# A change to a kernel

A Trainium2 kernel in Tile for eight cores. Each change is traced through the code before it is run; then its result is given, and at the end why.

## The reference

~~~python
import numpy as np
import jax
import jax.numpy as jnp
def _softmax(x, axis=-1):
    return jax.nn.softmax(x, axis=axis)
def _gelu(x):
    return jax.nn.gelu(x, approximate=True)
def _silu(x):
    return jax.nn.silu(x)
def _sigmoid(x):
    return jax.nn.sigmoid(x)
def _layernorm(x, axis=-1, eps=1e-05):
    m = jnp.mean(x, axis=axis, keepdims=True)
    v = jnp.var(x, axis=axis, keepdims=True)
    return (x - m) / jnp.sqrt(v + eps)
def _scatter_add(tgt, idx, src, axis=0):
    return tgt.at[idx].add(src)
def _segment_sum(src, seg, n):
    return jax.ops.segment_sum(src, seg, n)
kernel_name = 'mk_prb_d1_jaxref_r4_178fbd'
def setup_float32(seed: int=0):
    np.random.seed(seed)
    _w = jnp.asarray
    def _L0_attn_setup():
        import jax, jax.numpy as jnp
        import numpy as np
        B, T, DM = (4, 512, 256)
        H, DK, DV = (16, 64, 64)
        key = jax.random.key(0)
        ks = jax.random.split(key, 6)
        s = 0.02
        x = jax.random.normal(ks[0], (B, T, DM), dtype=jnp.float32)
        Wq = jax.random.normal(ks[1], (H, DM, DK), dtype=jnp.float32) * s
        Wk = jax.random.normal(ks[2], (H, DM, DK), dtype=jnp.float32) * s
        Wv = jax.random.normal(ks[3], (H, DM, DV), dtype=jnp.float32) * s
        Wo = jax.random.normal(ks[4], (H * DV, DM), dtype=jnp.float32) * s
        bo = jnp.zeros((DM,), dtype=jnp.float32)
        return {'x': x, 'Wq': Wq, 'Wk': Wk, 'Wv': Wv, 'Wo': Wo, 'bo': bo}
    _L0_attn_in = _L0_attn_setup()
    def _L0_ffn_setup():
        import jax, jax.numpy as jnp
        import numpy as np
        B, S, D = (2, 512, 256)
        I = 128
        E = 16
        TOP_K = 2
        def _mlp(x, wg, wu, wd):
            return jnp.einsum('bsi,id->bsd', jax.nn.silu(x @ wg) * (x @ wu), wd)
        key = jax.random.key(0)
        ks = jax.random.split(key, 10)
        sc_d = 1.0 / np.sqrt(D)
        sc_i = 1.0 / np.sqrt(I)
        return {'x': jax.random.normal(ks[0], (B, S, D), dtype=jnp.float32), 'gate_w': jax.random.normal(ks[1], (D, E), dtype=jnp.float32) * sc_d, 'gate_b': jnp.zeros((E,), dtype=jnp.float32), 'shared_wg': jax.random.normal(ks[2], (D, I), dtype=jnp.float32) * sc_d, 'shared_wu': jax.random.normal(ks[3], (D, I), dtype=jnp.float32) * sc_d, 'shared_wd': jax.random.normal(ks[4], (I, D), dtype=jnp.float32) * sc_i, 'experts_wg': jax.random.normal(ks[5], (E, D, I), dtype=jnp.float32) * sc_d, 'experts_wu': jax.random.normal(ks[6], (E, D, I), dtype=jnp.float32) * sc_d, 'experts_wd': jax.random.normal(ks[7], (E, I, D), dtype=jnp.float32) * sc_i}
    _L0_ffn_in = _L0_ffn_setup()
    _d = {'L0_attn_x': _L0_attn_in['x'], 'L0_attn_Wq': _L0_attn_in['Wq'], 'L0_attn_Wk': _L0_attn_in['Wk'], 'L0_attn_Wv': _L0_attn_in['Wv'], 'L0_attn_Wo': _L0_attn_in['Wo'], 'L0_attn_bo': _L0_attn_in['bo'], 'L0_ffn_gate_w': _L0_ffn_in['gate_w'], 'L0_ffn_gate_b': _L0_ffn_in['gate_b'], 'L0_ffn_shared_wg': _L0_ffn_in['shared_wg'], 'L0_ffn_shared_wu': _L0_ffn_in['shared_wu'], 'L0_ffn_shared_wd': _L0_ffn_in['shared_wd'], 'L0_ffn_experts_wg': _L0_ffn_in['experts_wg'], 'L0_ffn_experts_wu': _L0_ffn_in['experts_wu'], 'L0_ffn_experts_wd': _L0_ffn_in['experts_wd']}
    _x0 = _d['L0_attn_x']
    _d['L0_attn_x'] = jax.random.normal(jax.random.fold_in(jax.random.key(0), 1), (16, 512, 256), dtype=_x0.dtype)
    del _x0
    return _d
def reference_float32(L0_attn_x, L0_attn_Wq, L0_attn_Wk, L0_attn_Wv, L0_attn_Wo, L0_attn_bo, L0_ffn_gate_w, L0_ffn_gate_b, L0_ffn_shared_wg, L0_ffn_shared_wu, L0_ffn_shared_wd, L0_ffn_experts_wg, L0_ffn_experts_wu, L0_ffn_experts_wd):
    def _L0_attn_ref(x, Wq, Wk, Wv, Wo, bo):
        import jax, jax.numpy as jnp
        import numpy as np
        B, T, DM = (4, 512, 256)
        H, DK, DV = (16, 64, 64)
        Bx, Tx, _ = x.shape
        q = jnp.einsum('btd,hdk->bhtk', x, Wq)
        k = jnp.einsum('btd,hdk->bhtk', x, Wk)
        v = jnp.einsum('btd,hdv->bhtv', x, Wv)
        scale = k.shape[-1] ** (-0.5)
        wei = jnp.einsum('bhqk,bhsk->bhqs', q, k) * scale
        causal = jnp.tril(jnp.ones((Tx, Tx), dtype=bool))
        wei = jnp.where(causal, wei, -jnp.inf)
        wei = jax.nn.softmax(wei, axis=-1)
        out = jnp.einsum('bhqs,bhsv->bhqv', wei, v)
        out = out.transpose(0, 2, 1, 3).reshape(Bx, Tx, -1)
        out = out @ Wo + bo
        return out
    def _L0_ffn_ref(x, gate_w, gate_b, shared_wg, shared_wu, shared_wd, experts_wg, experts_wu, experts_wd):
        import jax, jax.numpy as jnp
        import numpy as np
        B, S, D = (2, 512, 256)
        I = 128
        E = 16
        TOP_K = 2
        def _mlp(x, wg, wu, wd):
            return jnp.einsum('bsi,id->bsd', jax.nn.silu(x @ wg) * (x @ wu), wd)
        router_logits = jax.nn.sigmoid(x @ gate_w + gate_b)
        expert_values, expert_indices = jax.lax.top_k(router_logits, k=TOP_K)
        expert_values = expert_values / jnp.sum(expert_values, axis=-1, keepdims=True)
        hg = jnp.einsum('bsd,edi->bsei', x, experts_wg)
        hu = jnp.einsum('bsd,edi->bsei', x, experts_wu)
        all_outputs = jnp.einsum('bsei,eid->bsed', jax.nn.silu(hg) * hu, experts_wd)
        selected = jnp.take_along_axis(all_outputs, expert_indices[..., None], axis=2)
        expert_weighted = jnp.sum(expert_values[..., None] * selected, axis=2)
        return x + _mlp(x, shared_wg, shared_wu, shared_wd) + expert_weighted
    x = L0_attn_x
    xn = _layernorm(x, axis=-1)
    x = x + _L0_attn_ref(xn, L0_attn_Wq, L0_attn_Wk, L0_attn_Wv, L0_attn_Wo, L0_attn_bo) + _L0_ffn_ref(xn, L0_ffn_gate_w, L0_ffn_gate_b, L0_ffn_shared_wg, L0_ffn_shared_wu, L0_ffn_shared_wd, L0_ffn_experts_wg, L0_ffn_experts_wu, L0_ffn_experts_wd)
    return x
_drawn_inputs = setup_float32
def setup_float32(seed=0):
    import zlib
    import numpy as np
    out = dict(_drawn_inputs(seed))
    spreads = {'L0_attn_bo': (0.0, 0.379), 'L0_ffn_gate_b': (0.0, 0.1)}
    factors = {'L0_attn_Wq': 8.0, 'L0_attn_Wk': 8.0, 'L0_attn_Wv': 5.061, 'L0_attn_Wo': 5.084}
    for name, (base, spread) in spreads.items():
        noise = np.random.default_rng([zlib.crc32(name.encode()), seed]).standard_normal(out[name].shape)
        drawn = base * np.exp(spread * noise) if base else spread * noise
        out[name] = jnp.asarray(drawn.astype(out[name].dtype))
    for name, factor in factors.items():
        out[name] = (out[name] * factor).astype(out[name].dtype)
    return out
def setup_inputs():
    return {k: jnp.asarray(v).astype(jnp.bfloat16) for k, v in setup_float32(0).items()}
def reference(**inputs):
    out = reference_float32(**{k: v.astype(jnp.float32) for k, v in inputs.items()})
    return jax.tree.map(lambda v: v.astype(jnp.bfloat16), out)
~~~

## The kernel

This version passes the check below.

~~~python
import contextlib
from concourse import bass, mybir
from concourse.libnrt import (
    PhysicalAddress,
    get_dma_mask_from_physical,
    logical_to_physical_core_id,
)
BF = mybir.dt.bfloat16
F32 = mybir.dt.float32
U32 = mybir.dt.uint32
I32 = mybir.dt.int32
ACTF = mybir.ActivationFunctionType
ALU = mybir.AluOpType
AX = mybir.AxisListType
ET = mybir.EngineType
_SH = ("core_a", "core_b", "hbm")
def input_shard_spec():
    return {"L0_attn_x": (_SH, None, None)}
def _mask_from(src_logical, dst_logical, node):
    s = logical_to_physical_core_id(src_logical, node, trn_type="TRN2")
    d = logical_to_physical_core_id(dst_logical, node, trn_type="TRN2")
    return get_dma_mask_from_physical(s, d), d
def kernel(tc, ins, outs):
    nc = tc.nc
    x_d = ins["L0_attn_x"]
    out_d = outs[0]
    pid = nc.sync.partition_id()
    NT = 8
    D = 256
    H = 16
    DK = 64
    E = 16
    I = 128
    NLOAD = 1
    RLO, RHI = 0.5, 1e25
    NM = 32
    PIECES = ((0, 2), (2, 2), (4, 1), (5, 1), (6, 1), (7, 1))
    with contextlib.ExitStack() as ctx:
        ent = ctx.enter_context
        const = ent(tc.sbuf_pool(name="const", bufs=1))
        big = ent(tc.sbuf_pool(name="big", bufs=1))
        wk = ent(tc.sbuf_pool(name="wk", bufs=2))
        ptp = ent(tc.sbuf_pool(name="ptp", bufs=4))
        ps_g = ent(tc.psum_pool(name="ps_g", bufs=8))
        scr_x = tc.dram_tile([NM * 128, D], BF, name="scr_x")
        scr_y = tc.dram_tile([NM * 128, D], BF, name="scr_y")
        x_sb = big.tile([128, NT, D], BF, name="x_sb")
        for b, j0, n in ((0, 0, 2), (0, 2, 2), (1, 0, 4)):
            nc.sync.dma_start(
                out=x_sb[:, 4 * b + j0 : 4 * b + j0 + n, :],
                in_=x_d[b, j0 * 128 : (j0 + n) * 128, :].rearrange("(j p) d -> p j d", p=128),
            )
        wq = big.tile([128, 2, H, DK], BF, name="wq")
        wkk = big.tile([128, 2, H, DK], BF, name="wkk")
        wv = big.tile([128, H, 2, DK], BF, name="wv")
        def wload(wt, nm, h0, h1):
            src = ins["L0_attn_" + nm][h0:h1, :, :].rearrange("h (p c) k -> p h c k", p=128)
            if nm == "Wv":
                nc.sync.dma_start(out=wt[:, h0:h1], in_=src)
            else:
                for c in range(2):
                    nc.sync.dma_start(out=wt[:, c, h0:h1], in_=src[:, :, c])
        wload(wkk, "Wk", 0, 8)
        wload(wq, "Wq", 0, 8)
        gw = const.tile([128, 2, E], BF, name="gw")
        nc.sync.dma_start(out=gw[:], in_=ins["L0_ffn_gate_w"][:, :].rearrange("(p c) e -> p c e", p=128))
        gb = const.tile([128, E], BF, name="gb")
        nc.sync.dma_start(out=gb[:], in_=ins["L0_ffn_gate_b"][None, :].to_broadcast([128, E]))
        wload(wv, "Wv", 0, 8)
        wload(wv, "Wv", 8, 16)
        wload(wkk, "Wk", 8, 16)
        wload(wq, "Wq", 8, 16)
        bo = const.tile([128, D], BF, name="bo")
        nc.sync.dma_start(out=bo[:], in_=ins["L0_attn_bo"][None, :].to_broadcast([128, D]))
        zt = const.tile([128, 2048], BF, name="zt")
        nc.vector.memset(zt[:], 0.0)
        for g in range(4):
            nc.sync.dma_start(out=scr_x[g * 1024 : (g + 1) * 1024, :].rearrange("(p j) d -> p (j d)", p=128), in_=zt[:])
        wg = big.tile([128, E + 1, 2, I], BF, name="wg")
        wu = big.tile([128, E + 1, 2, I], BF, name="wu")
        wd = big.tile([128, E + 1, D], BF, name="wd")
        for h in range(2):
            es = slice(8 * h, 8 * h + 8)
            nc.sync.dma_start(out=wg[:, es], in_=ins["L0_ffn_experts_wg"][es, :, :].rearrange("e (p c) i -> p e c i", p=128))
            nc.sync.dma_start(out=wu[:, es], in_=ins["L0_ffn_experts_wu"][es, :, :].rearrange("e (p c) i -> p e c i", p=128))
        nc.sync.dma_start(out=wg[:, E], in_=ins["L0_ffn_shared_wg"][:, :].rearrange("(p c) i -> p c i", p=128))
        nc.sync.dma_start(out=wu[:, E], in_=ins["L0_ffn_shared_wu"][:, :].rearrange("(p c) i -> p c i", p=128))
        nc.sync.dma_start(out=wd[:, E], in_=ins["L0_ffn_shared_wd"][:, :])
        nc.sync.dma_start(out=wd[:, 0:E], in_=ins["L0_ffn_experts_wd"][:, :, :].rearrange("e i d -> i e d"))
        wo = big.tile([128, 8, D], BF, name="wo")
        nc.sync.dma_start(out=wo[:], in_=ins["L0_attn_Wo"][:, :].rearrange("(c p) d -> p c d", p=128))
        warm = const.tile([128, 1], F32, name="warm")
        nc.vector.memset(warm[:], 1.0)
        epst = const.tile([128, 1], F32, name="epst")
        nc.vector.memset(epst[:], 1e-5)
        nc.scalar.activation(warm[:], warm[:], ACTF.Sqrt)
        ident = const.tile([128, 128], BF, name="ident")
        nc.gpsimd.memset(ident[:], 0.0)
        nc.gpsimd.affine_select(out=ident[:], in_=ident[:], compare_op=ALU.not_equal, fill=1.0, base=0, pattern=[[-1, 128]], channel_multiplier=1)
        iota16 = const.tile([128, E], F32, name="iota16")
        nc.gpsimd.iota(iota16[:], pattern=[[1, E]], base=0, channel_multiplier=0, allow_small_or_imprecise_dtypes=True)
        kthr = const.tile([128, 8], F32, name="kthr")
        nc.gpsimd.iota(kthr[:], pattern=[[128, 8]], base=0, channel_multiplier=0, allow_small_or_imprecise_dtypes=True)
        iotam = const.tile([128, 1], F32, name="iotam")
        nc.gpsimd.iota(iotam[:], pattern=[[0, 1]], base=0, channel_multiplier=1, allow_small_or_imprecise_dtypes=True)
        ones = const.tile([128, 128], BF, name="ones")
        nc.gpsimd.memset(ones[:], 1.0)
        onef = const.tile([128, E], F32, name="onef")
        nc.gpsimd.memset(onef[:], 1.0)
        tri = const.tile([128, 2, 128], BF, name="tri")
        nc.gpsimd.memset(tri[:], 1.0)
        nc.gpsimd.affine_select(out=tri[:], in_=tri[:], compare_op=ALU.is_ge, fill=0.0, base=0, pattern=[[0, 2], [1, 128]], channel_multiplier=-1)
        ltri = const.tile([128, 128], BF, name="ltri")
        nc.gpsimd.affine_select(out=ltri[:], in_=ones[:], compare_op=ALU.is_gt, fill=0.0, base=0, pattern=[[1, 128]], channel_multiplier=-1)
        vx = big.tile([128, NT, H, DK + 1], BF, name="vx")
        nc.gpsimd.memset(vx[:, :, :, DK : DK + 1], 1.0)
        for _ in range(52):
            wp = ps_g.tile([128, 128], F32, name="wp", tag="g")
            nc.tensor.matmul(wp[:], ident[:], ident[:])
        st = const.tile([128, NT, 6], F32, name="st")
        mv = const.tile([128, NT, 2], F32, name="mv")
        rstd = const.tile([128, NT], F32, name="rstd")
        xn = big.tile([128, NT, D], BF, name="xn")
        xnT = big.tile([128, 2, NT * 128], BF, name="xnT")
        def ln(b, after=None):
            for t in range(4 * b, 4 * b + 4):
                nc.vector.bn_stats(st[:, t, :], x_sb[:, t, :])
                nc.vector.bn_aggr(mv[:, t, :], st[:, t, :])
            sl = slice(4 * b, 4 * b + 4)
            nc.scalar.activation(rstd[:, sl], mv[:, sl, 1], ACTF.Sqrt, bias=epst[:])
            nc.vector.reciprocal(rstd[:, sl], rstd[:, sl])
            with tc.issue_after(after) if after else contextlib.nullcontext():
                for t in range(4 * b, 4 * b + 4):
                    nc.vector.tensor_scalar(xn[:, t, :], x_sb[:, t, :], mv[:, t, 0:1], rstd[:, t : t + 1], ALU.subtract, ALU.mult)
        def xnt(b):
            made = []
            for c in range(2):
                tp = ps_g.tile([128, 512], BF, name="tp", tag="g")
                for j in range(4):
                    nc.tensor.transpose(tp[:, j * 128 : (j + 1) * 128], xn[:, 4 * b + j, c::2], ident[:])
                if b or c:
                    made.append(nc.scalar.copy(xnT[:, c, b * 512 : (b + 1) * 512], tp[:]))
                else:
                    made.append(nc.vector.tensor_copy(xnT[:, c, b * 512 : (b + 1) * 512], tp[:]))
            return made
        res = big.tile([128, NT, D], F32, name="res")
        def resid(t):
            nc.gpsimd.tensor_tensor(res[:, t, :], x_sb[:, t, :], xn[:, t, :], ALU.add)
            nc.gpsimd.tensor_tensor(res[:, t, :], res[:, t, :], bo[:], ALU.add)
        sg = const.tile([128, NT, E], F32, name="sg")
        mx = const.tile([128, NT, 8], F32, name="mx")
        ix = const.tile([128, NT, 8], U32, name="ix")
        ixf = const.tile([128, 2, NT], F32, name="ixf")
        sm = const.tile([128, NT], F32, name="sm")
        wtop = const.tile([128, NT, 2], F32, name="wtop")
        oh = const.tile([128, 2, NT, E], F32, name="oh")
        mm = const.tile([128, NT, E], BF, name="mm")
        ce = const.tile([128, E, 8], F32, name="ce")
        cnt = const.tile([128, E], F32, name="cnt")
        endc = const.tile([128, E], F32, name="endc")
        posb = const.tile([128, NT, E], F32, name="posb")
        slf = const.tile([128, 2, NT], F32, name="slf")
        slot = const.tile([128, 2, NT], U32, name="slot")
        te = const.tile([NM, E], F32, name="te")
        tef = const.tile([NM, 1], F32, name="tef")
        teb = const.tile([NM, 1], BF, name="teb")
        tei = const.tile([1, NM], I32, name="tei")
        def router():
            lg = ps_g.tile([128, NT, E], F32, name="lg", tag="g")
            for t in range(NT):
                for c in range(2):
                    nc.tensor.matmul(lg[:, t, :], xnT[:, c, t * 128 : (t + 1) * 128], gw[:, c, :], start=(c == 0), stop=(c == 1))
            nc.vector.tensor_tensor(sg[:], lg[:], gb[:].unsqueeze(1).to_broadcast([128, NT, E]), ALU.add)
            nc.scalar.activation(sg[:], sg[:], ACTF.Exp, scale=-1.0)
            nc.vector.tensor_scalar(sg[:], sg[:], -1.0, -1.0, ALU.mult, ALU.add)
            for t in range(NT):
                nc.vector.max(mx[:, t, :], sg[:, t, :])
                nc.vector.max_index(ix[:, t, :], mx[:, t, :], sg[:, t, :])
            nc.vector.tensor_copy(ixf[:].rearrange("p k t -> p t k"), ix[:, :, 0:2])
            nc.vector.reciprocal(wtop[:], mx[:, :, 0:2])
            nc.vector.tensor_tensor(sm[:], wtop[:, :, 0], wtop[:, :, 1], ALU.add)
            nc.vector.reciprocal(sm[:], sm[:])
            nc.vector.tensor_tensor(wtop[:], wtop[:], sm[:].unsqueeze(2).to_broadcast([128, NT, 2]), ALU.mult)
            nc.vector.tensor_tensor(
                oh[:].rearrange("p k t e -> p (k t) e"),
                iota16[:].unsqueeze(1).to_broadcast([128, 2 * NT, E]),
                ixf[:].rearrange("p k t -> p (k t)").unsqueeze(2).to_broadcast([128, 2 * NT, E]),
                ALU.is_equal,
            )
            nc.vector.tensor_tensor(mm[:], oh[:, 0], oh[:, 1], ALU.add)
        def slots():
            rk = ps_g.tile([128, NT + 1, E], F32, name="rk", tag="g")
            for t in range(NT):
                for u in range(t):
                    nc.tensor.matmul(rk[:, t, :], ones[:], mm[:, u, :], start=(u == 0), stop=False)
                nc.tensor.matmul(rk[:, t, :], ltri[:], mm[:, t, :], start=(t == 0), stop=True)
            for u in range(NT):
                nc.tensor.matmul(rk[:, NT, :], ones[:], mm[:, u, :], start=(u == 0), stop=(u == NT - 1))
            nc.vector.tensor_tensor(ce[:], rk[:, NT, :].unsqueeze(2).to_broadcast([128, E, 8]), kthr[:].unsqueeze(1).to_broadcast([128, E, 8]), ALU.is_gt)
            nc.vector.tensor_reduce(cnt[:], ce[:], axis=AX.X, op=ALU.add)
            nc.vector.tensor_tensor_scan(endc[:], onef[:], cnt[:], 0.0, ALU.mult, ALU.add)
            nc.vector.tensor_tensor(cnt[:], endc[:], cnt[:], ALU.subtract)
            nc.vector.scalar_tensor_tensor(posb[:], cnt[:].unsqueeze(1).to_broadcast([128, NT, E]), 128.0, rk[:, 0:NT, :], ALU.mult, ALU.add)
            nc.vector.tensor_tensor(oh[:], oh[:], posb[:].unsqueeze(1).to_broadcast([128, 2, NT, E]), ALU.mult)
            nc.vector.tensor_reduce(slf[:], oh[:], axis=AX.X, op=ALU.add)
            nc.vector.tensor_copy(slot[:], slf[:])
            nc.vector.tensor_scalar(te[:], endc[0:NM, :], iotam[0:NM, 0:1], None, ALU.is_le)
            nc.vector.tensor_reduce(tef[:], te[:], axis=AX.X, op=ALU.add)
            nc.vector.tensor_copy(teb[:], tef[:])
        def tile_experts():
            tp = ps_g.tile([1, NM], F32, name="tep", tag="g")
            nc.tensor.matmul(tp[:], teb[:], ident[0:NM, 0:NM])
            nc.vector.tensor_scalar(tei[:], tp[:], float(E - 1), float(2 * I), ALU.min, ALU.mult)
        prev = []
        def scatter(t):
            for k in range(2):
                i = nc.gpsimd.indirect_dma_start(
                    out=scr_x[:, :],
                    out_offset=bass.IndirectOffsetOnAxis(ap=slot[:, k, t : t + 1], axis=0),
                    in_=xn[:, t, :],
                    in_offset=None,
                )
                for q in prev:
                    tc.declare_no_dep(i.ins, q.ins, reason="rows of two scatters are distinct slots")
                prev.append(i)
        ctxT = big.tile([128, 8, NT * 128], BF, name="ctxT")
        gath = [big.tile([128, 8, n, D], BF, name=f"gath{k}") for k, (t0, n) in enumerate(PIECES)]
        def mine(t):
            for k, (t0, n) in enumerate(PIECES):
                if t0 <= t < t0 + n:
                    return gath[k][:, 0, t - t0, :]
        def vproj(b, j, hf):
            t = 4 * b + j
            vp = ps_g.tile([128, 512], F32, name="vp", tag="g")
            for c in range(2):
                nc.tensor.matmul(vp[:], xnT[:, c, t * 128 : (t + 1) * 128], wv[:, hf * 8 : hf * 8 + 8, c, :], start=(c == 0), stop=(c == 1))
            nc.scalar.copy(vx[:, t, hf * 8 : hf * 8 + 8, 0:DK], vp[:].rearrange("p (h k) -> p h k", k=DK))
        def qkproj(b, qd, k, kT, qT):
            bs = slice(b * 512, (b + 1) * 512)
            p = 2 * qd + k
            for dst, w in ((kT, wkk), (qT, wq)):
                pp = ps_g.tile([128, 512], F32, name="pp", tag="g")
                for c in range(2):
                    nc.tensor.matmul(pp[:], w[:, c, 2 * p : 2 * p + 2, :], xnT[:, c, bs], start=(c == 0), stop=(c == 1))
                if (dst is kT and (qd < 2 if b == 0 else True)) or (b == 0 and qd == 0 and k):
                    nc.scalar.copy(dst[:, k, :], pp[:])
                else:
                    nc.vector.tensor_copy(dst[:, k, :], pp[:])
        def scores(kT, qT, k, i, out_ap_of, q0):
            for hh in range(2):
                pr = slice(64 * hh, 64 * hh + 64)
                nc.tensor.matmul(out_ap_of(hh), kT[pr, k, i * 128 : (i + 1) * 128], qT[pr, k, q0:512])
        def mask(pt, o, on_dve):
            blk = pt[:, :, o : o + 128]
            if on_dve:
                nc.vector.tensor_tensor(blk, blk, tri[:], ALU.mult)
            else:
                nc.gpsimd.affine_select(out=blk, in_=blk, compare_op=ALU.is_ge, fill=0.0, base=0, pattern=[[0, 2], [1, 128]], channel_multiplier=-1)
        def sc_ab(kT, qT, k, pts, on_dve):
            sA = [ps_g.tile([128, 512], F32, name=f"sA{hh}", tag="g") for hh in range(2)]
            scores(kT, qT, k, 0, lambda hh: sA[hh][:], 0)
            sB = [ps_g.tile([128, 512], F32, name=f"sB{hh}", tag="g") for hh in range(2)]
            scores(kT, qT, k, 1, lambda hh: sB[hh][:, 0:384], 128)
            scores(kT, qT, k, 3, lambda hh: sB[hh][:, 384:512], 384)
            pA = ptp.tile([128, 2, 512], BF, name="pA")
            for hh in range(2):
                nc.scalar.activation(pA[:, hh, :], sA[hh][:], ACTF.Exp, scale=0.125)
            mask(pA, 0, on_dve)
            pB = ptp.tile([128, 2, 512], BF, name="pB")
            for hh in range(2):
                nc.scalar.activation(pB[:, hh, :], sB[hh][:], ACTF.Exp, scale=0.125)
            for o in (0, 384):
                mask(pB, o, on_dve)
            pts[k, 0] = (pA, 0)
            pts[k, 1] = (pB, -128)
            pts[k, 3] = (pB, 0)
        def sc_c(kT, qT, pts, on_dve):
            sC = [ps_g.tile([128, 512], F32, name=f"sC{hh}", tag="g") for hh in range(2)]
            for k in range(2):
                scores(kT, qT, k, 2, lambda hh: sC[hh][:, k * 256 : k * 256 + 256], 256)
            pC = ptp.tile([128, 2, 512], BF, name="pC")
            for hh in range(2):
                nc.scalar.activation(pC[:, hh, :], sC[hh][:], ACTF.Exp, scale=0.125)
            for o in (0, 256):
                mask(pC, o, on_dve)
            pts[0, 2] = (pC, -256)
            pts[1, 2] = (pC, 0)
        rcall = const.tile([128, 8, 4, 4], F32, name="rcall")
        def pv(b, qd, pts, j, cs):
            rc = rcall[:, 4 * b + qd, j, :]
            cp = ps_g.tile([128, 4, DK + 1], F32, name="cp", tag="g")
            for k in range(2):
                for hh in range(2):
                    for i in range(j + 1):
                        pt, off = pts[k, i]
                        nc.tensor.matmul(
                            cp[:, 2 * k + hh, :],
                            pt[:, hh, off + j * 128 : off + (j + 1) * 128],
                            vx[:, 4 * b + i, 2 * (2 * qd + k) + hh, :],
                            start=(i == 0),
                            stop=(i == j),
                        )
            nc.vector.reciprocal(rc, cp[:, :, DK])
            return nc.vector.tensor_tensor(cs[:, j], cp[:, :, 0:DK], rc.unsqueeze(2).to_broadcast([128, 4, DK]), ALU.mult)
        def ctrans_j(b, qd, cs, j):
            t = 4 * b + j
            ct = ps_g.tile([128, 2, 128], BF, name="ctj", tag="g")
            for k in range(2):
                nc.tensor.transpose(ct[:, k, :], cs[:, j, 2 * k : 2 * k + 2, :], ident[:])
            nc.vector.tensor_copy(ctxT[:, 2 * qd : 2 * qd + 2, t * 128 : (t + 1) * 128], ct[:])
        def ctrans(b, qd, cs):
            ct = ps_g.tile([128, 2, 4, 128], BF, name="ct", tag="g")
            for k in range(2):
                for j in range(4):
                    nc.tensor.transpose(ct[:, k, j, :], cs[:, j, 2 * k : 2 * k + 2, :], ident[:])
            nc.vector.tensor_copy(ctxT[:, 2 * qd : 2 * qd + 2, b * 512 : (b + 1) * 512], ct[:].rearrange("p k j q -> p k (j q)"))
        hTs = big.tile([128, NT * 128], BF, name="hTs")
        def glu(gp, up, dst, n):
            th = wk.tile([128, n], F32, name=f"th{n}")
            nc.scalar.activation(th[:], gp, ACTF.Tanh, scale=0.5)
            hg = wk.tile([128, n], F32, name=f"hg{n}")
            nc.vector.scalar_tensor_tensor(hg[:], th[:], 1.0, gp, ALU.add, ALU.mult)
            nc.vector.scalar_tensor_tensor(dst, hg[:], 0.5, up, ALU.mult, ALU.mult)
        def shared(b):
            bs = slice(b * 512, (b + 1) * 512)
            for h in range(2):
                hs = slice(b * 512 + h * 256, b * 512 + h * 256 + 256)
                gu = ps_g.tile([128, 2, 256], F32, name="gu", tag="g")
                for w, k in ((wg, 0), (wu, 1)):
                    for c in range(2):
                        nc.tensor.matmul(gu[:, k, :], w[:, E, c, :], xnT[:, c, hs], start=(c == 0), stop=(c == 1))
                glu(gu[:, 0, :], gu[:, 1, :], hTs[:, hs], 256)
        evs = []
        def load_experts():
            for h in range(NLOAD):
                n = NM // NLOAD
                _, vals = nc.values_load_multi_w_load_instructions(
                    tei[0:1, h * n : (h + 1) * n], engines=[ET.PE], min_val=0, max_val=(E - 1) * 2 * I,
                    skip_runtime_bounds_check_because="a count clamped to 15, times 256, when written",
                )
                evs.extend(vals)
        def moe_steps(g):
            st = {}
            def load():
                xe = wk.tile([128, 4, D], BF, name="xe", bufs=3)
                nc.sync.dma_start(out=xe[:], in_=scr_x[g * 512 : (g + 1) * 512, :].rearrange("(j p) d -> p j d", p=128))
                tp = ps_g.tile([128, 2, 512], BF, name="xt", tag="g")
                for c in range(2):
                    for j in range(4):
                        nc.tensor.transpose(tp[:, c, j * 128 : (j + 1) * 128], xe[:, j, c::2], ident[:])
                xeT = wk.tile([128, 2, 512], BF, name="xeT")
                nc.vector.tensor_copy(xeT[:], tp[:])
                st["xeT"] = xeT
            def gate(m):
                xeT = st["xeT"]
                gu = ps_g.tile([128, 2, 2 * I], F32, name="gu", tag="g")
                for w, k in ((wg, 0), (wu, 1)):
                    wf = w[:, :, :, :].rearrange("p e c i -> p (e c i)")
                    for u in range(2):
                        j = 2 * m + u
                        for c in range(2):
                            nc.tensor.matmul(gu[:, k, u * I : (u + 1) * I], wf[:, bass.ds(evs[4 * g + j] + c * I, I)], xeT[:, c, j * I : (j + 1) * I], start=(c == 0), stop=(c == 1))
                hT = wk.tile([128, 2 * I], BF, name="hT", bufs=6)
                glu(gu[:, 0, :], gu[:, 1, :], hT[:], 2 * I)
                st["hT", m] = hT
            def down(m):
                if m == 0:
                    ysb = wk.tile([128, 4, D], BF, name="ysb")
                    st["ysb"] = ysb
                ysb = st["ysb"]
                wdf = wd[:, :, :].rearrange("p e d -> p (e d)")
                yp = ps_g.tile([128, 2, D], F32, name="yp", tag="g")
                for u in range(2):
                    nc.tensor.matmul(yp[:, u, :], st["hT", m][:, u * I : (u + 1) * I], wdf[:, bass.ds(evs[4 * g + 2 * m + u], D)])
                nc.scalar.copy(ysb[:, 2 * m : 2 * m + 2, :], yp[:])
                if m == 1:
                    nc.sync.dma_start(out=scr_y[g * 512 : (g + 1) * 512, :].rearrange("(j p) d -> p j d", p=128), in_=ysb[:])
            return {"L": load, "G0": lambda: gate(0), "G1": lambda: gate(1), "D0": lambda: down(0), "D1": lambda: down(1)}
        ygs = {}
        def combine(t):
            yg = wk.tile([128, 2, D], BF, name="yg", bufs=8)
            ygs[t] = yg
            for k in range(2):
                nc.gpsimd.indirect_dma_start(
                    out=yg[:, k, :],
                    out_offset=None,
                    in_=scr_y[:, :],
                    in_offset=bass.IndirectOffsetOnAxis(ap=slot[:, k, t : t + 1], axis=0),
                )
        def weigh(t, after):
            with tc.issue_after(after):
                for k in range(2):
                    nc.vector.scalar_tensor_tensor(res[:, t, :], ygs[t][:, k, :], wtop[:, t, k : k + 1], res[:, t, :], ALU.mult, ALU.add)
        def outp(t):
            ts = slice(t * 128, (t + 1) * 128)
            op = ps_g.tile([128, D], F32, name="op", tag="g")
            nc.tensor.matmul(op[:], hTs[:, ts], wd[:, E, :], start=True, stop=False)
            for p in range(8):
                nc.tensor.matmul(op[:], ctxT[:, p, ts], wo[:, p, :], start=False, stop=(p == 7))
            nc.vector.tensor_tensor(mine(t), op[:], res[:, t, :], ALU.add)
        ops = {}
        def outp_a(t):
            ts = slice(t * 128, (t + 1) * 128)
            op = ps_g.tile([128, D], F32, name="opp", tag="g")
            ops[t] = op[:]
            nc.tensor.matmul(ops[t], hTs[:, ts], wd[:, E, :], start=True, stop=False)
            for p in range(6):
                nc.tensor.matmul(ops[t], ctxT[:, p, ts], wo[:, p, :], start=False, stop=False)
        def outp_b(t):
            ts = slice(t * 128, (t + 1) * 128)
            for p in (6, 7):
                nc.tensor.matmul(ops[t], ctxT[:, p, ts], wo[:, p, :], start=False, stop=(p == 7))
            nc.vector.tensor_tensor(mine(t), ops[t], res[:, t, :], ALU.add)
        okf = const.tile([128, 128], F32, name="okf")
        okc = const.tile([128, 2], F32, name="okc")
        okb = const.tile([128, 2], BF, name="okb")
        flg = const.tile([128, 2], F32, name="flg")
        fa = const.tile([128, 8, 2], F32, name="fa")
        bad = const.tile([1, 1], I32, name="bad")
        badf = const.tile([1, 1], F32, name="badf")
        SPLIT = (0, 7, 8)
        def check_range(i):
            r = rcall[:, SPLIT[i] : SPLIT[i + 1]].rearrange("p a j h -> p (a j h)")
            o = okf[:, 16 * SPLIT[i] : 16 * SPLIT[i + 1]]
            nc.vector.tensor_scalar(o, r, RLO, None, ALU.is_gt)
            nc.vector.scalar_tensor_tensor(o, r, RHI, o, ALU.is_lt, ALU.mult)
            nc.vector.tensor_reduce(okc[:, i : i + 1], o, axis=AX.X, op=ALU.add)
            nc.vector.tensor_copy(okb[:, i : i + 1], okc[:, i : i + 1])
        def share_flag(cc):
            fp = ps_g.tile([128, 2], F32, name="fp", tag="g")
            nc.tensor.matmul(fp[:], ones[:], okb[:])
            for i in range(2):
                nc.vector.tensor_scalar(flg[:, i : i + 1], fp[:, i : i + 1], 128.0 * 16.0 * (SPLIT[i + 1] - SPLIT[i]) - 0.5, None, ALU.is_lt)
            cc.remote_dma_broadcast_einops(fa[:], flg[:], remote_sem=cc.sems[len(PIECES)], repeat="R p f -> S p R f")
            cc.wait_inc(cc.sems[len(PIECES)], 16, acquire=[fa[:]])
        def exact(b):
            bs = slice(b * 512, (b + 1) * 512)
            with tc.For_i(0, 8, 1) as p:
                kT = wk.tile([128, 2, 512], BF, name="kT")
                qT = wk.tile([128, 2, 512], BF, name="qT")
                for dst, w in ((kT, wkk), (qT, wq)):
                    pp = ps_g.tile([128, 512], F32, name="pp", tag="g")
                    for c in range(2):
                        wf = w[:, c].rearrange("p h k -> p (h k)")
                        nc.tensor.matmul(pp[:], wf[:, bass.ds(p * 128, 128)], xnT[:, c, bs], start=(c == 0), stop=(c == 1))
                    nc.vector.tensor_copy(dst[:, 0, :], pp[:])
                for j in range(4):
                    n = (j + 1) * 128
                    cx = wk.tile([128, 2, DK], BF, name="cx", bufs=1)
                    for hh in range(2):
                        pr = slice(64 * hh, 64 * hh + 64)
                        sp = ps_g.tile([128, 512], F32, name="sp", tag="g")
                        nc.tensor.matmul(sp[:, 0:n], qT[pr, 0, j * 128 : n], kT[pr, 0, 0:n])
                        sf = wk.tile([128, 512], F32, name="sf", bufs=1)
                        nc.vector.tensor_copy(sf[:, 0:n], sp[:, 0:n])
                        dg = sf[:, j * 128 : n]
                        nc.gpsimd.affine_select(out=dg, in_=dg, compare_op=ALU.is_ge, fill=-3.0e38, base=0, pattern=[[-1, 128]], channel_multiplier=1)
                        sm1 = wk.tile([128, 3], F32, name="sm1", bufs=1)
                        nc.vector.tensor_reduce(sm1[:, 0:1], sf[:, 0:n], axis=AX.X, op=ALU.max)
                        nc.vector.tensor_scalar(sm1[:, 0:1], sm1[:, 0:1], -0.125, None, ALU.mult)
                        pb = ptp.tile([128, 2, 512], BF, name="pA")
                        nc.scalar.activation(pb[:, 0, 0:n], sf[:, 0:n], ACTF.Exp, scale=0.125, bias=sm1[:, 0:1], accum_out=sm1[:, 1:2])
                        nc.vector.reciprocal(sm1[:, 2:3], sm1[:, 1:2])
                        tp = ps_g.tile([128, 512], BF, name="ptt", tag="g")
                        for i in range(j + 1):
                            nc.tensor.transpose(tp[:, i * 128 : (i + 1) * 128], pb[:, 0, i * 128 : (i + 1) * 128], ident[:])
                        nc.vector.tensor_copy(pb[:, 1, 0:n], tp[:, 0:n])
                        cp = ps_g.tile([128, DK], F32, name="cpx", tag="g")
                        for i in range(j + 1):
                            nc.tensor.matmul(cp[:], pb[:, 1, i * 128 : (i + 1) * 128], vx[:, 4 * b + i, bass.ds(2 * p + hh, 1), 0:DK], start=(i == 0), stop=(i == j))
                        nc.vector.tensor_scalar(cx[:, hh, :], cp[:], sm1[:, 2:3], None, ALU.mult)
                    ct = ps_g.tile([128, 128], BF, name="ctx", tag="g")
                    nc.tensor.transpose(ct[:], cx[:].rearrange("p h k -> p (h k)"), ident[:])
                    nc.vector.tensor_copy(ctxT[:, bass.ds(p, 1), b * 512 + j * 128 : b * 512 + n].rearrange("p a q -> p (a q)"), ct[:])
            for t in range(4 * b, 4 * b + 4):
                outp(t)
        def redo():
            nc.vector.tensor_reduce(badf[:], fa[0:1].rearrange("p r f -> p (r f)"), axis=AX.X, op=ALU.max)
            nc.vector.tensor_copy(bad[:], badf[:])
            flag = nc.values_load(bad[:], min_val=0, max_val=1, skip_runtime_bounds_check_because="a maximum of comparison results")
            with tc.If(flag == 1):
                exact(0)
                exact(1)
                with tc.collective(replica_groups=[list(range(8))], shared_outs=[g[:] for g in gath], sems=len(PIECES)) as cc:
                    for k in range(len(PIECES)):
                        send(cc, k)
                        gstore(k)
        def send(cc, k):
            for arm in tc.SwitchCoreId([ET.Pool], n=256):
                rank = arm.logical % 8
                base = arm.logical - rank
                if rank:
                    mask, dphys = _mask_from(arm.logical, base, arm.node_id_4)
                    pa = PhysicalAddress.from_phys(dphys, node_id=arm.node_id_4)
                    cc.remote_dma(
                        gath[k][:, rank],
                        gath[k][:, 0],
                        remote_sem=cc.sems[k],
                        pid=pa.pnc,
                        routing_id=pa.rid,
                        dma_engine_mask=mask,
                    )
                else:
                    if k == 0:
                        cc.wait_entry_barrier(synchronizes=[g[:] for g in gath])
                    tot = 0
                    for r in range(1, 8):
                        tot += bin(_mask_from(base + r, base, arm.node_id_4)[0]).count("1")
                    cc.wait_inc(cc.sems[k], tot, acquire=[gath[k][:, 1:8]])
        def gstore(k):
            t0, n = PIECES[k]
            for t in range(t0, t0 + n):
                b, j = t // 4, t % 4
                dst = out_d[b::2, j * 128 : (j + 1) * 128, :].rearrange("r p d -> p r d")
                nc.sync.dma_start(out=dst, in_=gath[k][:, :, t - t0, :], cond=pid == 0, cond_hint=False)
        with tc.collective(replica_groups=[list(range(8))], shared_outs=[g[:] for g in gath] + [fa[:]], sems=len(PIECES) + 1) as cc, tc.manual_schedule(engines={ET.PE}):
            units = [(b, qd) for b in range(2) for qd in range(4)]
            kq = {}
            live = {}
            def ship(k):
                send(cc, k)
                gstore(k)
            def proj(n, k):
                b, qd = units[n]
                if n not in kq:
                    kT = wk.tile([128, 2, 512], BF, name="kT")
                    qT = wk.tile([128, 2, 512], BF, name="qT")
                    kq[n] = (kT, qT)
                qkproj(b, qd, k, *kq[n])
            def S(n, i):
                live.setdefault(n, {})
                if i < 2:
                    sc_ab(*kq[n], i, live[n], n not in (3, 4, 7))
                else:
                    sc_c(*kq[n], live[n], n not in (3, 4, 7))
            css = {}
            def P(n, j):
                b, qd = units[n]
                if j == 0:
                    cs = wk.tile([128, 4, 4, DK], BF, name="cs")
                    css[n] = cs
                norm = pv(b, qd, live[n], j, css[n])
                if n in (5, 6):
                    weigh(4 * (n - 5) + j, norm.ins)
            def C(n):
                ctrans(*units[n], css[n])
            mo = [moe_steps(g) for g in range(8)]
            flat = []
            for r in range(11):
                for ph, lag in (("D0", 3), ("L", 0), ("G0", 1), ("D1", 3), ("G1", 1)):
                    g = r - lag
                    if 0 <= g < 8:
                        flat.append(mo[g][ph])
            V = lambda b, j, hf: (lambda: vproj(b, j, hf))
            v0 = [V(0, j, hf) for j in range(4) for hf in range(2)]
            v1 = [V(1, j, hf) for j in range(4) for hf in range(2)]
            SC = lambda t: (lambda: scatter(t))
            CB = lambda t: (lambda: combine(t))
            OA = lambda t: (lambda: outp(t))
            NOP = lambda: None
            RS = lambda t: (lambda: resid(t))
            SH = lambda b: (lambda: shared(b))
            fill = {
                0: v0[0:4] + [slots] + v0[4:8] + [tile_experts, SC(0), SC(1), SC(2)],
                1: v1[0:2] + [SC(3), SC(4)] + v1[2:4] + [SC(5), SH(0)],
                2: v1[4:6] + [SC(6)] + v1[6:8] + [SC(7), SH(1)],
                3: [load_experts] + flat[0:18],
                4: flat[18:40] + [RS(t) for t in range(8)],
                5: [CB(0), CB(1), CB(2), CB(3)],
                6: [CB(4), CB(5), CB(6), CB(7), NOP, NOP, NOP, OA(0), OA(1), lambda: ship(0), OA(2), OA(3), lambda: ship(1)],
                7: [],
            }
            ln(0)
            first = xnt(0)
            proj(0, 0)
            ln(1, after=first[0].ins)
            with tc.issue_after(first[1].ins):
                nc.scalar.activation(warm[:], rstd[:, 4:5], ACTF.Exp)
            xnt(1)
            router()
            proj(0, 1)
            for n in range(8):
                mains = [lambda n=n: S(n, 0)]
                if n:
                    mains += [lambda n=n, j=j: P(n - 1, j) for j in (0, 1)]
                if n + 1 < 8:
                    mains.append(lambda n=n: proj(n + 1, 0))
                mains.append(lambda n=n: S(n, 1))
                if n:
                    mains += [lambda n=n, j=j: P(n - 1, j) for j in (2, 3)]
                if n + 1 < 8:
                    mains.append(lambda n=n: proj(n + 1, 1))
                mains.append(lambda n=n: S(n, 2))
                if n:
                    mains.append(lambda n=n: C(n - 1))
                fl = fill[n]
                done = 0
                for i, m in enumerate(mains):
                    m()
                    upto = len(fl) * (i + 1) // len(mains)
                    for f in fl[done:upto]:
                        f()
                    done = upto
            CJ = lambda j: ctrans_j(1, 3, css[7], j)
            check_range(0)
            P(7, 0)
            P(7, 1)
            outp_a(4)
            P(7, 2)
            outp_a(5)
            P(7, 3)
            check_range(1)
            CJ(0)
            CJ(1)
            outp_b(4)
            ship(2)
            outp_a(6)
            CJ(2)
            outp_b(5)
            ship(3)
            outp_a(7)
            CJ(3)
            outp_b(6)
            ship(4)
            outp_b(7)
            ship(5)
            share_flag(cc)
        redo()
~~~

## The check

Each version is built for the chip and then run in the instruction-level simulator with its race detector on. The run must end, and the outputs must be finite and agree with the reference within bounds. A version can fail by a data race, a semaphore race, a deadlock, NaN or inf, wrong values, a read of memory that it has not written, or a refusal by the build. The simulator fills memory that was never written with NaN and refuses most reads of bytes that still belong to an earlier tile. Tile gives a tile its slot at its first write; tiles of one tag take their slots in the order in which the code first writes them, while other ready work may be reordered; a deadlock over slots is found when the kernel is built.

## Change 1, to the kernel above

~~~diff
--- before.py
+++ after.py
@@ -32,7 +32,9 @@
     E = 16
     I = 128
     NLOAD = 1
-    RLO, RHI = 0.5, 1e25
+    RLO, RHI = 1e-30, 1e33
+    SHIFT = 24.0
+    WLIM = (32.0 * 85.0) ** 2
     NM = 32
     PIECES = ((0, 2), (2, 2), (4, 1), (5, 1), (6, 1), (7, 1))
     with contextlib.ExitStack() as ctx:
@@ -53,15 +55,16 @@
         wq = big.tile([128, 2, H, DK], BF, name="wq")
         wkk = big.tile([128, 2, H, DK], BF, name="wkk")
         wv = big.tile([128, H, 2, DK], BF, name="wv")
-        def wload(wt, nm, h0, h1):
+        def wload(wt, nm, h0, h1, c=None):
             src = ins["L0_attn_" + nm][h0:h1, :, :].rearrange("h (p c) k -> p h c k", p=128)
             if nm == "Wv":
                 nc.sync.dma_start(out=wt[:, h0:h1], in_=src)
             else:
-                for c in range(2):
+                for c in range(2) if c is None else (c,):
                     nc.sync.dma_start(out=wt[:, c, h0:h1], in_=src[:, :, c])
-        wload(wkk, "Wk", 0, 8)
-        wload(wq, "Wq", 0, 8)
+        for c in range(2):
+            wload(wkk, "Wk", 0, 8, c)
+            wload(wq, "Wq", 0, 8, c)
         gw = const.tile([128, 2, E], BF, name="gw")
         nc.sync.dma_start(out=gw[:], in_=ins["L0_ffn_gate_w"][:, :].rearrange("(p c) e -> p c e", p=128))
         gb = const.tile([128, E], BF, name="gb")
@@ -143,6 +146,26 @@
                 else:
                     made.append(nc.vector.tensor_copy(xnT[:, c, b * 512 : (b + 1) * 512], tp[:]))
             return made
+        sq = const.tile([128, 512], BF, name="sq")
+        wss = const.tile([128, 2, 2], F32, name="wss")
+        wsb = const.tile([128, 2, 2], BF, name="wsb")
+        wprod = const.tile([128, 2], F32, name="wprod")
+        qgate = const.tile([128, 2], F32, name="qgate")
+        def weight_ss(hf, on_act):
+            for i, w in enumerate((wkk, wq)):
+                ws = w[:, 0, 8 * hf : 8 * hf + 8, :].rearrange("p h k -> p (h k)")
+                acc = wss[:, hf, i : i + 1]
+                if on_act:
+                    nc.scalar.activation(sq[:], ws, ACTF.Square, accum_out=acc)
+                else:
+                    nc.vector.scalar_tensor_tensor(sq[:], ws, 1.0, ws, ALU.mult, ALU.mult, accum_out=acc)
+        def q_gate(hf):
+            nc.vector.tensor_copy(wsb[:, hf, :], wss[:, hf, :])
+            gp = ps_g.tile([128, 2], F32, name="gp", tag="g")
+            nc.tensor.matmul(gp[:], ones[:], wsb[:, hf, :])
+            nc.vector.tensor_copy(wss[:, hf, :], gp[:])
+            nc.vector.tensor_tensor(wprod[:, hf : hf + 1], wss[:, hf, 0:1], wss[:, hf, 1:2], ALU.mult)
+            nc.vector.tensor_scalar(qgate[:, hf : hf + 1], wprod[:, hf : hf + 1], WLIM, None, ALU.is_le)
         res = big.tile([128, NT, D], F32, name="res")
         def resid(t):
             nc.gpsimd.tensor_tensor(res[:, t, :], x_sb[:, t, :], xn[:, t, :], ALU.add)
@@ -171,6 +194,7 @@
                 for c in range(2):
                     nc.tensor.matmul(lg[:, t, :], xnT[:, c, t * 128 : (t + 1) * 128], gw[:, c, :], start=(c == 0), stop=(c == 1))
             nc.vector.tensor_tensor(sg[:], lg[:], gb[:].unsqueeze(1).to_broadcast([128, NT, E]), ALU.add)
+            nc.vector.tensor_scalar(sg[:], sg[:], -80.0, None, ALU.max)
             nc.scalar.activation(sg[:], sg[:], ACTF.Exp, scale=-1.0)
             nc.vector.tensor_scalar(sg[:], sg[:], -1.0, -1.0, ALU.mult, ALU.add)
             for t in range(NT):
@@ -238,11 +262,17 @@
         def qkproj(b, qd, k, kT, qT):
             bs = slice(b * 512, (b + 1) * 512)
             p = 2 * qd + k
+            gate = qgate[:, qd // 2 : qd // 2 + 1]
             for dst, w in ((kT, wkk), (qT, wq)):
                 pp = ps_g.tile([128, 512], F32, name="pp", tag="g")
                 for c in range(2):
                     nc.tensor.matmul(pp[:], w[:, c, 2 * p : 2 * p + 2, :], xnT[:, c, bs], start=(c == 0), stop=(c == 1))
-                if (dst is kT and (qd < 2 if b == 0 else True)) or (b == 0 and qd == 0 and k):
+                on_act = (dst is kT and (qd < 2 if b == 0 else True)) or (b == 0 and qd == 0 and k)
+                if dst is qT and on_act:
+                    nc.scalar.activation(dst[:, k, :], pp[:], ACTF.Copy, scale=gate)
+                elif dst is qT:
+                    nc.vector.tensor_scalar(dst[:, k, :], pp[:], gate, None, ALU.mult)
+                elif on_act:
                     nc.scalar.copy(dst[:, k, :], pp[:])
                 else:
                     nc.vector.tensor_copy(dst[:, k, :], pp[:])
@@ -264,11 +294,11 @@
             scores(kT, qT, k, 3, lambda hh: sB[hh][:, 384:512], 384)
             pA = ptp.tile([128, 2, 512], BF, name="pA")
             for hh in range(2):
-                nc.scalar.activation(pA[:, hh, :], sA[hh][:], ACTF.Exp, scale=0.125)
+                nc.scalar.activation(pA[:, hh, :], sA[hh][:], ACTF.Exp, scale=0.125, bias=-SHIFT)
             mask(pA, 0, on_dve)
             pB = ptp.tile([128, 2, 512], BF, name="pB")
             for hh in range(2):
-                nc.scalar.activation(pB[:, hh, :], sB[hh][:], ACTF.Exp, scale=0.125)
+                nc.scalar.activation(pB[:, hh, :], sB[hh][:], ACTF.Exp, scale=0.125, bias=-SHIFT)
             for o in (0, 384):
                 mask(pB, o, on_dve)
             pts[k, 0] = (pA, 0)
@@ -280,7 +310,7 @@
                 scores(kT, qT, k, 2, lambda hh: sC[hh][:, k * 256 : k * 256 + 256], 256)
             pC = ptp.tile([128, 2, 512], BF, name="pC")
             for hh in range(2):
-                nc.scalar.activation(pC[:, hh, :], sC[hh][:], ACTF.Exp, scale=0.125)
+                nc.scalar.activation(pC[:, hh, :], sC[hh][:], ACTF.Exp, scale=0.125, bias=-SHIFT)
             for o in (0, 256):
                 mask(pC, o, on_dve)
             pts[0, 2] = (pC, -256)
@@ -414,8 +444,8 @@
         okf = const.tile([128, 128], F32, name="okf")
         okc = const.tile([128, 2], F32, name="okc")
         okb = const.tile([128, 2], BF, name="okb")
-        flg = const.tile([128, 2], F32, name="flg")
-        fa = const.tile([128, 8, 2], F32, name="fa")
+        flg = const.tile([128, 4], F32, name="flg")
+        fa = const.tile([128, 8, 4], F32, name="fa")
         bad = const.tile([1, 1], I32, name="bad")
         badf = const.tile([1, 1], F32, name="badf")
         SPLIT = (0, 7, 8)
@@ -427,6 +457,7 @@
             nc.vector.tensor_reduce(okc[:, i : i + 1], o, axis=AX.X, op=ALU.add)
             nc.vector.tensor_copy(okb[:, i : i + 1], okc[:, i : i + 1])
         def share_flag(cc):
+            nc.vector.tensor_scalar(flg[:, 2:4], qgate[:], 0.5, None, ALU.is_lt)
             fp = ps_g.tile([128, 2], F32, name="fp", tag="g")
             nc.tensor.matmul(fp[:], ones[:], okb[:])
             for i in range(2):
@@ -561,7 +592,7 @@
             RS = lambda t: (lambda: resid(t))
             SH = lambda b: (lambda: shared(b))
             fill = {
-                0: v0[0:4] + [slots] + v0[4:8] + [tile_experts, SC(0), SC(1), SC(2)],
+                0: v0[0:4] + [slots] + v0[4:8] + [lambda: weight_ss(1, False), lambda: q_gate(1), tile_experts, SC(0), SC(1), SC(2)],
                 1: v1[0:2] + [SC(3), SC(4)] + v1[2:4] + [SC(5), SH(0)],
                 2: v1[4:6] + [SC(6)] + v1[6:8] + [SC(7), SH(1)],
                 3: [load_experts] + flat[0:18],
@@ -571,7 +602,9 @@
                 7: [],
             }
             ln(0)
+            weight_ss(0, True)
             first = xnt(0)
+            q_gate(0)
             proj(0, 0)
             ln(1, after=first[0].ins)
             with tc.issue_after(first[1].ins):
@@ -618,11 +651,11 @@
             CJ(2)
             outp_b(5)
             ship(3)
+            share_flag(cc)
             outp_a(7)
             CJ(3)
             outp_b(6)
             ship(4)
             outp_b(7)
             ship(5)
-            share_flag(cc)
         redo()
~~~

### Trace

1. Hunks in order.
 - `RLO, RHI = 1e-30, 1e33`; new `SHIFT`, `WLIM`.
 - `wload` gains `c`; the first four loads of `wkk`/`wq` interleave by `c`.
 - New const tiles `sq` [128,512] BF, `wss`, `wsb`, `wprod`, `qgate`; functions `weight_ss`, `q_gate` (PSUM tile `gp`, tag "g").
 - Router: a max with -80 on `sg`.
 - `qkproj`: the qT evacuation multiplies by `gate`.
 - Three score Exp groups gain `bias=-SHIFT`.
 - `flg` becomes [128,4], `fa` [128,8,4]; `share_flag` writes columns 2:4.
 - `fill[0]` gains `weight_ss(1, False)` and `q_gate(1)`; the head calls `weight_ss(0, True)` and `q_gate(0)`.
 - `share_flag(cc)` moves from after `ship(5)` to after `ship(3)`.

2. Range constants. The old `RLO` = 0.5 asks 1/sum > 0.5, so sum < 2. With Wq and Wk of spread 0.02*8 = 0.16 and 256 inputs, q and k have spread 2.56, and a scaled score has spread 2.56²*8*0.125 = 6.55. Sums far above 2 are certain, so the old kernel always set the flag and entered `exact`. After the change the fast path decides the output, so the old pass says little about that path. It must be traced.

3. New range with the data. Row 0 has one key: a score of -30 gives exp(-54), about 3.5e-24, with reciprocal 2.8e23, below 1e33. A score of +45 gives exp(21), about 1.3e9, times at most 512, with reciprocal above 1e-12. All 128 values of `rcall` per partition lie inside. Counts: 16*7 = 112 and 16 per partition, exact in bf16; the matmul gives 14336 and 2048 against thresholds less 0.5. Flags 0.

4. Gate value. `ws` covers c=0 and eight heads: 128*512 = 65536 values of mean square 0.0256, about 1678. The product is about 2.8e6 against WLIM = 2720² = 7.4e6, so `is_le` gives 1.0 for both halves. `wsb` in bf16 moves this under a percent. qT is multiplied by exactly 1.

5. Is the fast path itself right? `pB` holds i=1 for q 128..511 at columns 0..383 with offset -128: j=1 reads 0:128, j=3 reads 256:384. i=3 sits at 384 with offset 0: j=3 reads 384:512. `pC` offset -256 for k=0 gives j=2 at 0:128; offset 0 for k=1 gives 256:384. Masks at 0, at 0 and 384, and at 0 and 256 are exactly the diagonal blocks, keeping q >= s. Masked entries are finite before multiplication by zero.

6. Normalisation. The factor exp(-24) enters numerator and the ones column of `vx` alike and cancels in `pv`. exp(-60) is a normal bf16 magnitude. PSUM groups in `cp` are completed one head after another, so a later start that clears the bank's bits leaves finished data; the Trainium skill's PSUM page says only bits are cleared. `sA0` and `sA1` use different row tiles but are separate tiles, hence separate banks.

7. Fast-path output order. For n=6 there are 10 mains and 13 fillers. After main i=5, 13*6//10 = 7 fillers have run, through NOP index 6. After i=6 (P(5,3)) nine have run, including OA(0) and OA(1). So `weigh(0..3)` precede. `outp_a(4)` uses p 0..5, ready after C(6) in n=7; `outp_b(4)` follows CJ(0). `weigh(4..7)` run in P(6,j) in n=7. `gath[:,0]` is written before its `send`. Correct.

8. First reads of `qgate`. Column 0: written in `q_gate(0)` before `proj(0, 0)`. Column 1: written in `fill[0]`, all emitted by the end of n=0; the first use with qd=2 is `proj(2, 0)`, in n=1. `wss[:, 1]` is written by `weight_ss(1, False)` just before. `ones` is set on GpSimd earlier. `sq` is write-only scratch, its overwrites tracked as WAW by Tile. All bytes are written first.

9. Deadlock through PE order? PE is manual. `gp` of `q_gate(0)` needs `wkk`, `wq`, `ones` and ACT's Square, none of which waits on later PE work. Its last reader is a vector copy, then the slot frees. `fp` now comes between `outp_b(5)` and `outp_a(7)`; at that point `opp` for t=6 is held, one slot of eight. Closed.

10. Moved `share_flag`. Its inputs `okb` come from both `check_range` calls, earlier; `flg` columns 0,1 come from `fp`, 2:4 from `qgate`, so all four are written before the broadcast. Each core ships pieces 0..3, broadcasts, waits for 16, then ships 4 and 5. Rank 0 waits for pieces 0..3, which the others send without needing its flags. No cycle. Semaphore `cc.sems[6]` is its own; the widened payload changes bytes, not senders. `redo` reads `fa[0:1]` after the acquire, all 32 values.

11. Operand legality. `tensor_scalar` from PSUM with an SBUF [128,1] fp32 scalar is legal. Copy with a pointer scale and Square with an accumulator are ACTIVATE forms. `bias=-SHIFT` is a float; the Trainium skill's ScalarE page allows immediate or [128,1] bias, though the builder's handling of an arbitrary float is not shown. The `accum_out` keyword on `scalar_tensor_tensor` is likewise not shown; were its reduction a product, the gate would still pass.

12. Space, per partition with 32-byte padding.
 - big: four 4096 tiles 16384; wg, wu, wd 26112; wo 4096; vx 16640; xn, xnT 8192; res 8192; ctxT 16384; gath 32768; hTs 2048: 130816.
 - const before: about 11776, `zt` being 4096 of it.
 - wk: kT, qT 8192; th, hg 4096; xe 6144; xeT 4096; hT 3072; ysb 4096; yg 8192; cs 4096; cx, sf, sm1 2336: 44320.
 - ptp: 3*4*2048 = 24576.
 - Sum 211488. Added: sq 1024, four small tiles 128, fa 64: 1216. New total 212704 against 208 KiB = 212992. It fits by 288 bytes, if the usable size is exactly 208 KiB; the SBUF page writes "≈208".

13. Router clamp and load order. `max` with -80 leaves these logits alone and precedes the Exp; four loads cover c=0,1 of both weights, same bytes as before.

14. Weighing. No data fault was found: flags are 0, the fast path gives the reference, ordering holds. The remaining risks are build refusals: the small slack in space and the float bias. The riskiest new access is the read of `qgate` column 1, closed by `lambda: q_gate(1)` in `fill[0]`. Forecast: it passes.

Verdict before the run: it passes the check (chance of passing: 66 in 100).

### Result

The version passed the check.

## Why change 1 passed

A near version produced NaN or inf:

~~~text
concourse.bass_interp.WorkerFailure: Worker process crashed during simulation: 1 (exit code 1), 2 (exit code 1), 3 (exit code 1), 4 (exit code 1), 5 (exit code 1), 6 (exit code 1), 7 (exit code 1), 8 (exit code 1)
Worker 1 raised bass_rust.NonfiniteError: dt.float32@sA0_447_set:[[512, 128], [1, 512]]_acted has 29269 nonfinite elements, 44.66094970703125%
(The other workers' errors are in this exception's `raised`, and on stderr.)
~~~

From that version to this one (the hunks that bear on the fault; 10 others are left out):

~~~diff
--- before.py
+++ after.py
@@ -33,5 +33,7 @@
     I = 128
     NLOAD = 1
-    RLO, RHI = 0.5, 1e25
+    RLO, RHI = 1e-30, 1e33
+    SHIFT = 24.0
+    WLIM = (32.0 * 85.0) ** 2
     NM = 32
     PIECES = ((0, 2), (2, 2), (4, 1), (5, 1), (6, 1), (7, 1))
@@ -265,9 +295,9 @@
             pA = ptp.tile([128, 2, 512], BF, name="pA")
             for hh in range(2):
-                nc.scalar.activation(pA[:, hh, :], sA[hh][:], ACTF.Exp, scale=12.5)
+                nc.scalar.activation(pA[:, hh, :], sA[hh][:], ACTF.Exp, scale=0.125, bias=-SHIFT)
             mask(pA, 0, on_dve)
             pB = ptp.tile([128, 2, 512], BF, name="pB")
             for hh in range(2):
-                nc.scalar.activation(pB[:, hh, :], sB[hh][:], ACTF.Exp, scale=12.5)
+                nc.scalar.activation(pB[:, hh, :], sB[hh][:], ACTF.Exp, scale=0.125, bias=-SHIFT)
             for o in (0, 384):
                 mask(pB, o, on_dve)
@@ -281,5 +311,5 @@
             pC = ptp.tile([128, 2, 512], BF, name="pC")
             for hh in range(2):
-                nc.scalar.activation(pC[:, hh, :], sC[hh][:], ACTF.Exp, scale=12.5)
+                nc.scalar.activation(pC[:, hh, :], sC[hh][:], ACTF.Exp, scale=0.125, bias=-SHIFT)
             for o in (0, 256):
                 mask(pC, o, on_dve)
~~~

The most fragile place is the unnormalised Exp of the scores, which subtracts no row maximum. From the code, q and k have spread 2.56, so raw scores have spread about 2.56² × 8 = 52.4. With `scale=0.125` that is about 6.55. With `bias=-SHIFT`, an inf needs a scaled score above about 88.7 + 24 = 112.7, some 17 spreads out.

The near version has `scale=12.5` and no bias. Its exponent's spread is about 655, so fp32 overflows above 88.7/655 = 0.135 spreads. A normal law puts about 44.6% there, and the message counts 44.66094970703125% nonfinite elements in the `_acted` result of `sA0`. The rule is fp32's range; the message supplies the refusal of nonfinite elements. `mask` and `exact` come too late to help.

The scale alone keeps this data finite: the starting kernel had 0.125 without a shift and passed. The shift adds headroom and cancels in `pv`, because numerator and ones column carry the same factor. The new `RLO, RHI = 1e-30, 1e33` accepts the shifted reciprocals, so the fast path likely stands here without the redo. `WLIM` is met (about 2.8e6 against 7,398,400), so the gate is 1. Inputs large enough to close the gate are not run.

On a chip. No chip run of this version is shown, and a pass in the simulator leaves that open.

The trace in hindsight. The forecast was right. Steps 2 and 3 decided it: score spread 6.55, and +45 giving exp(21). No step set the exponent against fp32's limit near 88.7, and step 14 ranked the `qgate` read riskiest instead.

Step 10 is false: "broadcasts, waits for 16, then ships 4 and 5". `cc.wait_inc` here holds no engine itself; with `acquire=[fa[:]]` the later accesses of `fa`, in `redo`, wait. "Rank 0 waits for pieces 0..3" errs likewise: the later accesses of `gath[k][:, 1:8]` wait. Its finding of no cycle stands.

Step 12 recounts to 212704 against about 208 KiB, which leaves little spare. The result settles that the build accepts the space, the float bias and `accum_out`, doubts that steps 11 and 12 left open on unseen builder behaviour.

To carry over. When a change touches the scale or bias of an Exp taken without a row maximum, compute the spread of its exponent from the inputs and compare it with fp32's limit near 88.7; a later mask or redo cannot undo an inf that the check refuses.
